# A change to a kernel

A Trainium2 kernel in raw Bass. Each change is traced through the code before it is run; then its result is given, and at the end why.

## The inputs

From the reference program:

~~~python
kernel_name = 'mk_xattn_ffn_d2_seqx_r4_27d458'
~~~

The reference program's inputs, by name, type and shape:

~~~text
x: float32 [8, 256, 256]
ctx_768: float32 [8, 256, 192]
L0_xattn_Wq: float32 [256, 512]
L0_xattn_Wk: float32 [192, 512]
L0_xattn_Wv: float32 [192, 512]
L0_xattn_Wo: float32 [512, 256]
L0_xattn_bo: float32 [256]
L0_ffn_ln1_w: float32 [256]
L0_ffn_ln1_b: float32 [256]
L0_ffn_w_qkv: float32 [256, 768]
L0_ffn_w_proj: float32 [256, 256]
L0_ffn_ln2_w: float32 [256]
L0_ffn_ln2_b: float32 [256]
L0_ffn_gate_w: float32 [256, 8]
L0_ffn_gate_b: float32 [8]
L0_ffn_w1: float32 [8, 256, 1024]
L0_ffn_w2: float32 [8, 1024, 256]
L1_xattn_Wq: float32 [256, 256]
L1_xattn_bq: float32 [256]
L1_xattn_Wk: float32 [192, 256]
L1_xattn_bk: float32 [256]
L1_xattn_Wv: float32 [192, 256]
L1_xattn_bv: float32 [256]
L1_ffn_router_W: float32 [256, 15]
L1_ffn_router_b: float32 [15]
L1_ffn_sW1: float32 [256, 256]
L1_ffn_sb1: float32 [256]
L1_ffn_sW2: float32 [256, 256]
L1_ffn_sb2: float32 [256]
L1_ffn_eW1: float32 [15, 256, 256]
L1_ffn_eb1: float32 [15, 256]
L1_ffn_eW2: float32 [15, 256, 256]
L1_ffn_eb2: float32 [15, 256]
~~~

## The kernel

This version passes the check below. Parts that the changes do not touch are left out, as marked.

~~~python
from contextlib import ExitStack
import concourse.bass as bass
from concourse import mybir
F32 = mybir.dt.float32
BF16 = mybir.dt.bfloat16
F16 = mybir.dt.float16
I32 = mybir.dt.int32
ALU = mybir.AluOpType
ACT = mybir.ActivationFunctionType
AX = mybir.AxisListType.X
P = 128
B, S, D = 8, 256, 256
NT = B * S // P
QT = S // P
KD = D // P
CP, KC = 96, 2
# ... lines 17 to 21 left out
E1, HID1, TOP1 = 15, 256, 3
# ... lines 23 to 26 left out
class Chain:
    def __init__(self, eng, sem, base):
        self.eng, self.sem, self.base, self.k = eng, sem, base, 0
    def done(self, ins):
        self.k += 1
        ins.then_inc(self.sem, 1)
    def wait(self):
        self.eng.wait_ge(self.sem, self.base + self.k)
def ge(eng, sem, value):
    if not isinstance(value, int) or value > 0:
        eng.wait_ge(sem, value)
# ... lines 38 to 40 left out
    def take(self, parts, *shape, dt=F32):
        n = 1
        for s in shape:
            n *= s
        w = n if dt in (F32, I32) else (n + 1) // 2
        v = self.region[0:parts, self.at:self.at + w]
        self.at += (w + 7) // 8 * 8
        assert self.at <= self.words, (self.at, self.words)
        if dt != F32:
            v = v.bitcast(dt)
        names = "abcd"[:len(shape)]
        if len(shape) > 1:
            v = v.rearrange("p (" + " ".join(names) + ") -> p " + " ".join(names), **dict(zip(names, shape)))
        return v
def tile2(t, b):
    return t[:, bass.ds(b * (QT * D), QT * D)]
def tile1(t, b, q):
    return t[:, bass.ds(b * (QT * D) + q * D, D)]
def layernorm(dve, ch, src, dst, ln, nth, done=None):
    stats, mv, var, rstd = ln["stats"], ln["mv"], ln["var"], ln["rstd"]
    for q in range(QT):
        ch.done(dve.bn_stats(stats[:, q, :], src(q)))
    ch.wait()
    dve.memset(ln["spare"], 0.0)
    for q in range(QT):
        ch.done(dve.bn_aggr(mv[:, q, :], stats[:, q, :]))
    ch.wait()
    dve.tensor_scalar(var, mv[:, :, 1], EPS, None, ALU.add).then_inc(ln["var_ready"], 1)
    dve.wait_ge(ln["rstd_ready"], nth + 1)
    for q in range(QT):
        ins = dve.tensor_scalar(dst(q), src(q), mv[:, q, 0:1], rstd[:, q:q + 1], ALU.subtract, ALU.mult)
        if done is None:
            ch.done(ins)
    if done is not None:
        ins.then_inc(done, 1)
LN_STEPS = 4
def ln_stats(dve, ln, src, nth):
    for q in range(QT):
        dve.bn_stats(ln["stats"][:, q, :], src(q)).then_inc(ln["own"], 1)
def ln_variance(dve, ln, nth):
    dve.wait_ge(ln["own"], nth * 4 + 2)
    dve.memset(ln["spare"], 0.0)
    for q in range(QT):
        dve.bn_aggr(ln["mv"][:, q, :], ln["stats"][:, q, :]).then_inc(ln["own"], 1)
    dve.wait_ge(ln["own"], nth * 4 + 4)
    dve.tensor_scalar(ln["var"], ln["mv"][:, :, 1], EPS, None, ALU.add).then_inc(ln["var_ready"], 1)
def ln_apply(dve, ln, src, dst, nth):
    dve.wait_ge(ln["rstd_ready"], nth + 1)
    for q in range(QT):
        ins = dve.tensor_scalar(dst(q), src(q), ln["mv"][:, q, 0:1], ln["rstd"][:, q:q + 1], ALU.subtract, ALU.mult)
    return ins
def ln_buffers(m, cv, tag):
    return dict(stats=cv.take(P, QT, 6), mv=cv.take(P, QT, 2), var=cv.take(P, QT), rstd=cv.take(P, QT),
                var_ready=m["sem"](tag + "var_ready"), rstd_ready=m["sem"](tag + "rstd_ready"), power=m["power"][:, :], spare=cv.take(P, 1), own=m["sem"](tag + "ln_own"))
def ln_power(pool, ln, nth):
    pool.wait_ge(ln["var_ready"], nth + 1)
    pool.tensor_tensor(ln["rstd"], ln["var"], ln["power"], ALU.pow).then_inc(ln["rstd_ready"], 1)
def build(nc, a, out):
    ctx = ExitStack()
    with ctx:
        def sb(name, shape, dt=F32):
            return ctx.enter_context(nc.sbuf_tensor(name, shape, dt))
        def sem(name):
            return ctx.enter_context(nc.semaphore(name))
# ... lines 105 to 115 left out
        m["ident"] = sb("ident", [P, P])
        m["power"] = sb("power", [P, QT])
# ... lines 118 to 125 left out
        m["psum"] = [ctx.enter_context(nc.psum_tensor(f"bank{i}", [P, 512], F32)) for i in range(8)]
# ... lines 127 to 134 left out
        m["sem"] = sem
# ... lines 136 to 215 left out
            dve.tensor_reduce(c["nmax"][:, h % 2, :], c["s_ps"][h % 2][:, :].rearrange("p (q k) -> p q k", q=QT),
                              AX, ALU.max, negate=True).then_inc(c["max_done"], 1)
# ... lines 218 to 222 left out
            dve.tensor_copy(c["pT"][:, 1, :, :].rearrange("p k q -> p (k q)"), c["pt_ps"][1][:, :])\
# ... lines 224 to 227 left out
def head_buffers(m, cv, heads, dv, tag):
    sem, ps = m["sem"], m["psum"]
    return dict(
        p=cv.take(P, 2, QT, S), pT=cv.take(P, 2, QT, S), v=cv.take(P, QT, heads, dv + 1),
        att=cv.take(P, QT, heads * dv), nmax=cv.take(P, 2, QT), rec=cv.take(P, 2, QT),
        s_ps=ps[0:2], pt_ps=ps[2:4], o_ps=ps[4:6], ident=m["ident"][:, :],
# ... lines 234 to 236 left out
        job=sem(tag + "job"), act_ev=sem(tag + "act_ev"), dve_ev=sem(tag + "dve_ev"),
        xn_ready=sem(tag + "xn_ready"), own=sem(tag + "own"), start=sem(tag + "start"))
def cross0(nc, a, m):
    cv = Carve(m["w2"], m["W1WORDS"])
    c = head_buffers(m, cv, H0, DH0, "c0_")
    wq = cv.take(P, KD, H0 * DH0)
    wk = cv.take(CP, KC, H0 * DH0)
    wv = cv.take(CP, KC, H0 * DH0)
    wo = cv.take(P, H0 * DH0 // P, D)
    bo = cv.take(P, D)
    ctxT = cv.take(CP, KC, S)
    xn = cv.take(P, QT, D)
    xb = cv.take(P, QT * D)
    xnT = cv.take(P, KD, S)
# ... lines 251 to 253 left out
    ln = ln_buffers(m, cv, "c0_")
    g = dict(heads=H0, dh=DH0, dv=DH0, rows=lambda h: (DH0 * (h % 2), h // 2))
    sem = m["sem"]
    x_in, wq_in, wkv_in, wo_in, ctx_in = (sem("c0_" + s) for s in ("x_in", "wq_in", "wkv_in", "wo_in", "ctx_in"))
    xb_ready = sem("c0_xb_ready")
    L = m["psum"][6:8]
    x, ident = m["x"], m["ident"]
    NJ, NA, ND = 10, 5, 5
    OWN = LN_STEPS + H0
    with nc.Block() as block:
        @block.sync
        def _(sp):
# ... lines 266 to 276 left out
            for name in ("wq", "wk", "wv", "wp", "ln1", "ln2", "ln2w", "ln2b", "gw", "gb"):
                src = a["s_" + name]
                if name in ("ln2w", "ln2b", "gb"):
                    src = src.partition_broadcast(P)
# ... lines 281 to 288 left out
        def _(pool):
# ... lines 290 to 311 left out
        def _(pe):
# ... lines 313 to 317 left out
            with pe.Fori(0, B) as b:
# ... lines 319 to 366 left out
                pe.wait_ge(c["act_ev"], NA * b + 5)
                pe.wait_ge(c["dve_ev"], ND * b + 5)
# ... lines 369 to 374 left out
        def _(act):
            act.wait_ge(c["start"], 4)
            with act.Fori(0, B) as b:
                act.wait_ge(c["job"], NJ * b + 1)
                act.copy(c["kT"][:, 0:2, :].rearrange("p m s -> p (m s)"), L[0][:, :]).then_inc(c["act_ev"], 1)
                act.wait_ge(c["job"], NJ * b + 3)
                act.copy(c["v"][:, 0, :, 0:DH0], L[0][:, :].rearrange("p (h w) -> p h w", h=H0)).then_inc(c["act_ev"], 1)
                act.wait_ge(c["job"], NJ * b + 5)
                act.copy(xnT.rearrange("p k s -> p (k s)"), L[0][:, :]).then_inc(c["act_ev"], 1)
                act.wait_ge(c["job"], NJ * b + 7)
                act.mul(c["qT"][:, 2:4, :].rearrange("p m s -> p (m s)"), L[0][:, :], DH0 ** -0.5).then_inc(c["act_ev"], 1)
                heads_act(act, c, g, b)
                act.wait_ge(c["job"], NJ * b + 8)
                act.copy(attT[:, 0:2, :].rearrange("p m s -> p (m s)"), L[1][:, :]).then_inc(c["act_ev"], 1)
        @block.vector
        def _(dve):
            dve.wait_ge(x_in, 16)
            dve.nop().then_inc(c["dve_ev"], 1)
            dve.wait_ge(c["start"], 4)
            with dve.Fori(0, B) as b:
                ch = Chain(dve, c["own"], b * OWN)
                layernorm(dve, ch, lambda q: tile1(x, b, q), lambda q: xn[:, q, :], ln, b, c["xn_ready"])
                dve.wait_ge(c["job"], NJ * b + 2)
                dve.tensor_copy(c["kT"][:, 2:4, :].rearrange("p m s -> p (m s)"), L[1][:, :]).then_inc(c["dve_ev"], 1)
                dve.wait_ge(c["job"], NJ * b + 4)
                dve.tensor_copy(c["v"][:, 1, :, 0:DH0], L[1][:, :].rearrange("p (h w) -> p h w", h=H0)).then_inc(c["dve_ev"], 1)
                dve.wait_ge(c["job"], NJ * b + 6)
                dve.tensor_scalar(c["qT"][:, 0:2, :].rearrange("p m s -> p (m s)"), L[1][:, :], DH0 ** -0.5, None,
                                  ALU.mult).then_inc(c["dve_ev"], 1)
                heads_dve(dve, ch, c, g, b)
                dve.wait_ge(c["job"], NJ * b + 9)
                dve.tensor_copy(attT[:, 2:4, :].rearrange("p m s -> p (m s)"), L[0][:, :]).then_inc(c["dve_ev"], 1)
                dve.wait_ge(c["job"], NJ * b + 10)
                dve.wait_ge(xb_ready, b + 1)
                dve.tensor_tensor(tile2(x, b), L[1][:, :], xb, ALU.add).then_inc(c["dve_ev"], 1)
                assert ch.k == OWN, ch.k
def self0_weights(m):
    cv = Carve(m["r"], m["RW"])
# ... lines 413 to 417 left out
def self0(nc, a, m):
    w = self0_weights(m)
    cv, cw = w["carve"], Carve(m["w2"], m["W1WORDS"])
    cw.at = m["W1WORDS"] // 2
    G, W = H1 // 2, DH1 + 1
    TERMS = 6
    p = cv.take(P, 2, QT, S)
    pT = cv.take(P, 4, QT * S)
# ... lines 426 to 430 left out
    xn, zT, attT = cv.take(P, QT, D), cv.take(P, KD, S), cv.take(P, KD, S)
    pool_spare = cv.take(P, 1)
    nmax, rec = cv.take(P, 2, QT), cv.take(P, 2, QT * G)
    z2T = attT
    qS, kS = cw.take(TERMS * DH1, H1, S, dt=BF16), cw.take(TERMS * DH1, H1, S, dt=BF16)
    qp, kp = [[cw.take(P, 2 * S, dt=BF16) for _ in range(3)] for _ in range(2)]
    rq, rk, y1, n2, tmp = cw.take(P, 2 * S), cw.take(P, 2 * S), cw.take(P, QT * D), cw.take(P, QT, D), cw.take(P, QT, D)
    sem = m["sem"]
    ln = [ln_buffers(m, cv, f"s0_ln{i}_") for i in range(3)]
    (s_full, max_done, exp_done, pt_full, pt_ev, p2_dve, p2_pool, o_done, att_done, rec_ready, ones_set,
     f_job, f_act, f_dve, f_pool, t_job, t_act, t_dve, y0_ready, xn_ready, n2_ready, x_added, t_pool) = (
        sem("s0_" + s) for s in (
# ... lines 443 to 445 left out
    q_out, k_out = sem("s0_q_out"), sem("s0_k_out")
    half_in = [sem(f"s0_half_in{i}") for i in range(2)]
    qD, kD = m["q_parts"], m["k_parts"]
    s_ps, pt_ps, o_ps, f_ps, t_ps = m["psum"][0:2], m["psum"][2:4], m["psum"][4:6], m["psum"][6], m["psum"][7]
    x, z, ident = m["x"], m["z"], m["ident"]
    lg = m["logits"][:, 0:NT * E0]
# ... lines 452 to 462 left out
    def pe_T(pe, b, h):
        ge(pe, exp_done, n * b + h + 1)
        ge(pe, pt_ev, n * b + h - 1)
        for kt in range(QT):
            for q in range(QT):
                at = kt * S + q * P
                ins = pe.transpose(pt_ps[h % 2][:, at:at + P], p[:, h % 2, q, kt * P:(kt + 1) * P], ident[:, :])
        ins.then_inc(pt_full, 1)
    def pe_PV(pe, b, par, h):
        if h == 0:
            ge(pe, f_act, 4 * b + 4)
# ... lines 474 to 477 left out
            ge(pe, p2_dve, (n // 2) * b + h // 2 + 1)
        else:
            ge(pe, p2_pool, (n // 2) * b + h // 2 + 1)
        for q in range(QT):
            o = o_ps[h // G][:, (q * G + h % G) * W:(q * G + h % G + 1) * W]
            k = 0
            for kt in range(QT):
                cols = slice(kt * S + q * P, kt * S + (q + 1) * P)
                for lhsT in (p1[:, h % 4, kt, q * P:(q + 1) * P, 1], p2[:, h % 4, cols]):
                    for v in (v1, v2):
                        ins = pe.matmul(o, lhsT, v[:, par, kt * H1 + h, :], start=(k == 0), stop=(k == 4 * QT - 1))
                        k += 1
# ... lines 490 to 496 stand in the diff
            for k in range(KD):
                for q in range(QT):
# ... lines 499 to 515 stand in the diff
                for k in range(KD):
                    ins = pe.matmul(f_ps[:, q * D:(q + 1) * D], zT[:, k, q * P:(q + 1) * P], w["wv"][:, k, :],
                                    start=(k == 0), stop=(k == KD - 1))
            ins.then_inc(f_job, 1)
        if tail and s == 6:
            ge(pe, att_done, 2 * t + 2)
            ge(pe, t_dve, 2 * t)
            for k in range(KD):
                for q in range(QT):
                    ins = pe.transpose(t_ps[:, k * S + q * P:k * S + (q + 1) * P],
                                       att[:, 1 - par, q, k * P:(k + 1) * P], ident[:, :])
            ins.then_inc(t_job, 1)
# ... lines 528 to 534 left out
        if tail and s == 13:
            ge(pe, n2_ready, t + 1)
            ge(pe, t_dve, 2 * t + 1)
            for k in range(KD):
                for q in range(QT):
                    ins = pe.transpose(t_ps[:, k * S + q * P:k * S + (q + 1) * P], n2[:, q, k * P:(k + 1) * P],
                                       ident[:, :])
# ... lines 542 to 549 left out
    def pe_turn(pe, b, par, front, heads, tail):
        for s in range(n):
            if heads:
                pe_S(pe, b, s)
            if s < LAG_T and tail:
                pe_T(pe, b - 1, n + s - LAG_T)
            if s >= LAG_T and heads:
                pe_T(pe, b, s - LAG_T)
            if s < LAG_PV and tail:
                pe_PV(pe, b - 1, 1 - par, n + s - LAG_PV)
            if s >= LAG_PV and heads:
                pe_PV(pe, b, par, s - LAG_PV)
            pe_side(pe, s, b, par, front, tail)
    def act_E(act, b, h):
        ge(act, max_done, n * b + h + 1)
        ge(act, pt_full, n * b + h - 1)
        for q in range(QT):
            ins = act.activation(p[:, h % 2, q, :], s_ps[h % 2][:, q * S:(q + 1) * S], ACT.Exp,
                                 bias=nmax[:, h % 2, q:q + 1])
        ins.then_inc(exp_done, 1)
    def act_C(act, b, h):
        ge(act, pt_full, n * b + h + 1)
        ge(act, o_done, n * b + h - 3)
# ... lines 573 to 593 stand in the diff
        if tail and s == 6:
            ge(act, t_job, 4 * t + 1)
            act.copy(attT.rearrange("p k s -> p (k s)"), t_ps[:, :]).then_inc(t_act, 1)
        if tail and s == 13:
            ge(act, t_job, 4 * t + 3)
            for k in range(KD):
                ins = act.activation(z2T[:, k, :], t_ps[:, k * S:(k + 1) * S], ACT.Identity,
                                     bias=w["ln2"][:, 1, k:k + 1], scale=w["ln2"][:, 0, k:k + 1])
            ins.then_inc(t_act, 1)
    def act_turn(act, b, par, front, heads, tail):
        for s in range(n):
            if s < LAG_T and tail:
                act_C(act, b - 1, n + s - LAG_T)
            if s >= LAG_T and heads:
                act_C(act, b, s - LAG_T)
            if heads:
                act_E(act, b, s)
            act_side(act, s, b, par, front, tail)
    def dve_M(dve, b, h):
        ge(dve, s_full, n * b + h + 1)
        dve.tensor_reduce(nmax[:, h % 2, :], s_ps[h % 2][:, :].rearrange("p (q k) -> p q k", q=QT),
                          AX, ALU.max, negate=True).then_inc(max_done, 1)
    def rest(eng, b, h, done):
        ge(eng, pt_ev, n * b + h + 1)
        eng.tensor_tensor(p2[:, h % 4, :], pT[:, h % 4, :], p1[:, h % 4, :, :, 1].rearrange("p k n -> p (k n)"),
                          ALU.subtract).then_inc(done, 1)
    def dve_F(dve, b, par, g):
        ge(dve, o_done, n * b + G * (g + 1))
        ge(dve, t_job, 4 * (b - 2) + 1)
        o = o_ps[g][:, 0:QT * G * W].rearrange("p (c w) -> p c w", w=W)
        dve.reciprocal(rec[:, g, :], o[:, :, DH1]).then_inc(rec_ready, 1)
        ge(dve, rec_ready, 2 * b + g + 1)
        for q in range(QT):
            ins = dve.tensor_tensor(att[:, par, q, g * P:(g + 1) * P].rearrange("p (h w) -> p h w", w=DH1),
                                    o[:, q * G:(q + 1) * G, 0:DH1],
                                    rec[:, g, q * G:(q + 1) * G].unsqueeze(2).to_broadcast([P, G, DH1]), ALU.mult)
        ins.then_inc(att_done, 1)
    def dve_side(dve, s, b, par, front, tail):
        f, t = b + 1, b - 1
# ... lines 633 to 657 stand in the diff
        if tail and s == 5:
            dve_F(dve, t, 1 - par, 1)
        if tail and s == 8:
            ge(dve, t_job, 4 * t + 2)
            ge(dve, x_added, t)
            dve.tensor_tensor(y1, t_ps[:, :], tile2(z, t), ALU.add).then_inc(t_dve, 1)
        if tail and s == 9:
            ge(dve, t_dve, 2 * t + 1)
            dve.memset(ln[1]["spare"], 0.0)
            ln_stats(dve, ln[2], lambda q: y1[:, q * D:(q + 1) * D], t)
        if tail and s == 10:
            ln_variance(dve, ln[2], t)
        if tail and s == 12:
            ge(dve, t_pool, 2 * t)
            ge(dve, t_job, 4 * t - 1)
            ln_apply(dve, ln[2], lambda q: y1[:, q * D:(q + 1) * D], lambda q: n2[:, q, :], t).then_inc(n2_ready, 1)
        if tail and s == 15:
            ge(dve, t_job, 4 * t + 4)
            dve.tensor_tensor(lg[:, bass.ds(t * (QT * E0), QT * E0)].rearrange("p (q e) -> p q e", q=QT),
                              t_ps[:, 0:QT * E0].rearrange("p (q e) -> p q e", q=QT),
                              w["gb"].unsqueeze(1).to_broadcast([P, QT, E0]), ALU.add).then_inc(t_dve, 1)
    def dve_turn(dve, b, par, front, heads, tail):
        for s in range(n):
            if heads:
                dve_M(dve, b, s)
            if s == 1 and tail:
                rest(dve, b - 1, n - 2, p2_dve)
            if s >= LAG_R and (s - LAG_R) % 2 == 0 and heads:
                rest(dve, b, s - LAG_R, p2_dve)
            if s == G + LAG_PV and heads:
                dve_F(dve, b, par, 0)
            dve_side(dve, s, b, par, front, tail)
    def pool_turn(pool, b, par, front, heads, tail):
        f, t = b + 1, b - 1
        for s in range(n):
            if s < LAG_R and (s - LAG_R) % 2 == 1 and tail:
                rest(pool, b - 1, n + s - LAG_R, p2_pool)
            if s >= LAG_R and (s - LAG_R) % 2 == 1 and heads:
# ... lines 696 to 705 stand in the diff
                ge(pool, f_pool, 4 * f + 2 * c + 1)
                pool.tensor_tensor(parts[2], r, parts[1], ALU.subtract).then_inc(f_pool, 1)
            if tail and s == 10:
                ge(pool, t_dve, 2 * t + 1)
                pool.tensor_tensor(tile2(x, t), tile2(x, t), y1, ALU.add).then_inc(x_added, 1)
            if tail and s == 11:
                ln_power(pool, ln[2], t)
            if tail and s == 13:
                ge(pool, n2_ready, t + 1)
                pool.tensor_tensor(tmp, n2, w["ln2w"].unsqueeze(1).to_broadcast([P, QT, D]), ALU.mult).then_inc(t_pool, 1)
                ge(pool, t_pool, 2 * t + 1)
                pool.tensor_tensor(tile2(z, t).rearrange("p (q d) -> p q d", q=QT), tmp,
                                   w["ln2b"].unsqueeze(1).to_broadcast([P, QT, D]), ALU.add).then_inc(t_pool, 1)
    def sp_front(sp, f, par):
        def out_q(i, at):
            ge(sp, *at)
            sp.dma_start(qD[par, i].rearrange("d g n -> (d g) n"), qp[i]).then_inc(q_out, 16)
        def out_k(i, lo, rep, at):
            ge(sp, *at)
            sp.dma_start(kD[par, lo:lo + rep].rearrange("r d g n -> (d g) r n"),
                         kp[i].unsqueeze(1).to_broadcast([P, rep, 2 * S])).then_inc(k_out, 16)
        out_q(0, (f_act, 4 * f + 2))
        out_k(0, 0, 3, (f_act, 4 * f + 3))
# ... lines 729 to 743 left out
    def turns(eng, turn):
        turn(eng, -1, 1, True, False, False)
        turn(eng, 0, 0, True, True, False)
        turn(eng, 1, 1, True, True, True)
        turn(eng, 2, 0, True, True, True)
        with eng.Fori(1, B // 2 - 1) as i:
            turn(eng, i * 2 + 1, 1, True, True, True)
            turn(eng, i * 2 + 2, 0, True, True, True)
        turn(eng, B - 1, 1, False, True, True)
        turn(eng, B, 0, False, False, True)
    with nc.Block() as block:
        @block.sync
        def _(sp):
# ... lines 757 to 765 left out
        def _(pool):
            pool.memset(v1.rearrange("p a g w -> p (a g) w")[:, :, DH1:W], 1.0).then_inc(ones_set, 1)
            pool.memset(v2.rearrange("p a g w -> p (a g) w")[:, :, DH1:W], 0.0).then_inc(ones_set, 1)
            pool.wait_ge(m["w_self_in"], 16 * NW)
            pool.wait_ge(m["zero_fill"], 16 * 6)
            pool.nop().then_inc(ones_set, 1)
            turns(pool, pool_turn)
        @block.tensor
        def _(pe):
            pe.wait_ge(ones_set, 3)
# ... lines 776 to 778 left out
        def _(act):
# ... lines 780 to 782 left out
        def _(dve):
            dve.wait_ge(ones_set, 3)
            dve.wait_ge(m["w_self_in"], 16 * NW)
            turns(dve, dve_turn)
def route(nc, a, m, which):
    E, top, tiles = (E0, 1, TILES0) if which == 0 else (E1, TOP1, TILES1)
    tag = f"r{which}_"
    cv = Carve(m["r"], m["RW"])
    if which == 0:
        cv.at = 4000
# ... lines 793 to 798 left out
    sem = m["sem"]
    own, oh_ready, rank_ready = sem(tag + "own"), sem(tag + "oh_ready"), sem(tag + "rank_ready")
    mask_in, slots_ready, sent = sem(tag + "mask_in"), sem(tag + "slots_ready"), sem(tag + "sent")
    lg = m["logits"][:, 0:NT * E].rearrange("p (t e) -> p t e", t=NT)
# ... lines 803 to 805 left out
    src = m["z"]
# ... lines 807 to 810 left out
    with nc.Block() as block:
        @block.sync
        def _(sp):
# ... lines 814 to 822 left out
        def _(pe):
# ... lines 824 to 832 left out
        def _(dve):
            ch = Chain(dve, own, 0)
# ... lines 835 to 891 left out
        if which == 1:
            @block.scalar
            def _(act):
# ... lines 895 to 897 left out
        def _(pool):
# ... lines 899 to 905 left out
def moe(nc, a, m, which):
# ... lines 907 to 911 left out
    cv = Carve(m["r"], m["RW"])
# ... lines 913 to 922 left out
    sem = m["sem"]
# ... lines 924 to 927 left out
    ps = m["psum"]
# ... lines 929 to 989 left out
    def load(sp, j, p):
        sp.dma_start(zt[:, p, :], zs[bass.ds(j * P, P), :]).then_inc(z_in[p], 16)
    def store(sp, j, p):
        sp.wait_ge(y_ready, j + 1)
        sp.dma_start(ys[bass.ds(j * P, P), :], y[:, p, :]).then_inc(y_out[p], 16)
    TURNS = (tiles - 3) // 2
    LEFT = tiles - 2 * TURNS
    with nc.Block() as block:
        @block.sync
        def _(sp):
# ... lines 1000 to 1021 left out
        def _(pe):
# ... lines 1023 to 1054 left out
        def _(act):
# ... lines 1056 to 1071 left out
        def _(dve):
# ... lines 1073 to 1078 left out
            with dve.Fori(1, TURNS) as i:
# ... lines 1080 to 1087 left out
def join0(nc, a, m):
    cv = Carve(m["w1"], m["W1WORDS"])
    got = cv.take(P, NT, D)
    sem = m["sem"]
    row_in, joined = sem("j0_row_in"), sem("j0_joined")
    with nc.Block() as block:
        @block.gpsimd
        def _(pool):
            for t in range(NT):
                pool.indirect_dma_start(got[:, t, :], None, m["ys0"],
                                        bass.IndirectOffsetOnAxis(m["slots"][:, 0, t:t + 1], 0)).then_inc(row_in, 16)
        @block.vector
        def _(dve):
            dve.wait_ge(row_in, 16 * NT)
            dve.tensor_tensor(m["x"][:, :], m["x"][:, :], got.rearrange("p t d -> p (t d)"), ALU.add).then_inc(joined, 1)
def cross1(nc, a, m):
# ... lines 1104 to 1277 stand in the diff
    b2 = cv.take(E1 + 1, D)
    cwT = cv.take(E1 + 1, NT, P)
    sem = m["sem"]
    row_in, b_in, cw_full, cwT_ready, bias_full, joined, stored = (
        sem("j1_" + s) for s in ("row_in", "b_in", "cw_full", "cwT_ready", "bias_full", "joined", "stored"))
    ps, x = m["psum"], m["x"]
    with nc.Block() as block:
        @block.sync
        def _(sp):
            sp.dma_start(b2, a["b2"]).then_inc(b_in, 16)
            for b in range(B):
                sp.wait_ge(joined, (QT * TOP1) * (b + 1))
                sp.dma_start(out[:, b * QT * D:(b + 1) * QT * D], tile2(x, b)).then_inc(stored, 16)
            sp.wait_ge(stored, 16 * B)
        @block.gpsimd
        def _(pool):
            for t in range(NT):
                for k in range(TOP1):
                    pool.indirect_dma_start(got[:, k, t, :], None, m["ys1"],
                                            bass.IndirectOffsetOnAxis(m["slots"][:, k, t:t + 1], 0)).then_inc(row_in, 16)
        @block.tensor
        def _(pe):
            for j in range(4):
                for t in range(4):
                    ins = pe.transpose(ps[j][0:E1 + 1, t * P:(t + 1) * P], m["cw"][:, 4 * j + t, :], m["ident"][:, :])
# ... lines 1303 to 1312 left out
        def _(act):
            for j in range(4):
                act.wait_ge(cw_full, j + 1)
                act.copy(cwT[:, 4 * j:4 * j + 4, :].rearrange("p t s -> p (t s)"), ps[j][0:E1 + 1, :]).then_inc(cwT_ready, 1)
        @block.vector
        def _(dve):
            own = sem("j1_own")
            for b in range(B):
                dve.wait_ge(bias_full, b + 1)
                dve.tensor_tensor(tile2(x, b), tile2(x, b), ps[4 + b % 4][:, :], ALU.add).then_inc(own, 1)
                dve.wait_ge(own, b + 1)
                dve.wait_ge(row_in, 16 * NT * TOP1)
                for k in range(TOP1):
                    for q in range(QT):
# ... lines 1327 to 1329 left out
                        dve.scalar_tensor_tensor(x[:, t * D:(t + 1) * D], got[:, k, t, :], m["top_p"][:, k, t:t + 1],
                                                 x[:, t * D:(t + 1) * D], ALU.mult, ALU.add).then_inc(joined, 1)
# ... lines 1332 to 1383 left out
~~~

## The check

Each version is built for the chip and then run in the instruction-level simulator with its race detector on. The run must end, and the outputs must be finite and agree with the reference within bounds. A version can fail by a data race, a semaphore race, a deadlock, NaN or inf, wrong values, a read of memory that it has not written, or a refusal by the build. The simulator fills memory that was never written with NaN and refuses most reads of bytes that still belong to an earlier tile.

## Change 1, to the kernel above

~~~diff
--- before.py
+++ after.py
@@ -490,7 +490,7 @@
         ins.then_inc(o_done, 1)
     def pe_side(pe, s, b, par, front, tail):
         f, t = b + 1, b - 1
-        if front and s == 4:
+        if front and s == 5:
             ge(pe, xn_ready, f + 1)
             ge(pe, f_act, 4 * f)
             ge(pe, f_dve, 3 * f)
@@ -499,17 +499,17 @@
                     ins = pe.transpose(f_ps[:, k * S + q * P:k * S + (q + 1) * P], xn[:, q, k * P:(k + 1) * P],
                                        ident[:, :])
             ins.then_inc(f_job, 1)
-        if front and s in (5, 7):
-            ge(pe, f_act, 4 * f + (1 if s == 5 else 2))
-            if s == 7:
+        if front and s in (6, 8):
+            ge(pe, f_act, 4 * f + (1 if s == 6 else 2))
+            if s == 8:
                 ge(pe, f_dve, 3 * f + 1)
-            wt = w["wq"] if s == 5 else w["wk"]
+            wt = w["wq"] if s == 6 else w["wk"]
             for i in range(2):
                 for k in range(KD):
                     ins = pe.matmul(f_ps[:, i * S:(i + 1) * S], wt[:, k, i * P:(i + 1) * P], zT[:, k, :],
                                     start=(k == 0), stop=(k == KD - 1))
             ins.then_inc(f_job, 1)
-        if front and s == 9:
+        if front and s == 10:
             ge(pe, f_act, 4 * f + 3)
             ge(pe, f_dve, 3 * f + 2)
             for q in range(QT):
@@ -573,21 +573,21 @@
         act.copy(pT[:, h % 4, :], pt_ps[h % 2][:, :]).then_inc(pt_ev, 1)
     def act_side(act, s, b, par, front, tail):
         f, t = b + 1, b - 1
-        if front and s == 4:
+        if front and s == 5:
             ge(act, f_job, 4 * f + 1)
             for k in range(KD):
                 ins = act.activation(zT[:, k, :], f_ps[:, k * S:(k + 1) * S], ACT.Identity,
                                      bias=w["ln1"][:, 1, k:k + 1], scale=w["ln1"][:, 0, k:k + 1])
             ins.then_inc(f_act, 1)
-        if front and s == 5:
+        if front and s == 6:
             ge(act, f_job, 4 * f + 2)
             ge(act, q_out, 48 * f)
             act.mul(qp[0], f_ps[:, :], DH1 ** -0.5).then_inc(f_act, 1)
-        if front and s == 7:
+        if front and s == 8:
             ge(act, f_job, 4 * f + 3)
             ge(act, k_out, 48 * f)
             act.copy(kp[0], f_ps[:, :]).then_inc(f_act, 1)
-        if front and s == 9:
+        if front and s == 10:
             ge(act, f_job, 4 * f + 4)
             ge(act, o_done, n * (f - 1))
             act.copy(v1[:, 1 - par, :, 0:DH1], f_ps[:, :].rearrange("p (g w) -> p g w", w=DH1)).then_inc(f_act, 1)
@@ -633,25 +633,25 @@
         if front and s == 0:
             ln_stats(dve, ln[0], lambda q: tile1(x, f, q), f)
             ln_variance(dve, ln[0], f)
-        if front and s == 1:
+        if front and s == 2:
             ln_apply(dve, ln[0], lambda q: tile1(x, f, q), lambda q: tile1(z, f, q), f).then_inc(y0_ready, 1)
             ge(dve, y0_ready, f + 1)
             dve.memset(ln[1]["spare"], 0.0)
             ln_stats(dve, ln[1], lambda q: tile1(z, f, q), f)
-        if front and s == 2:
+        if front and s == 3:
             ln_variance(dve, ln[1], f)
-        if front and s == 3:
+        if front and s == 4:
             ge(dve, f_job, 4 * f - 3)
             ln_apply(dve, ln[1], lambda q: tile1(z, f, q), lambda q: xn[:, q, :], f).then_inc(xn_ready, 1)
-        if front and s == 5:
+        if front and s == 6:
             ge(dve, f_act, 4 * f + 2)
             ge(dve, f_pool, 4 * f - 2)
             dve.scalar_tensor_tensor(rq, f_ps[:, :], DH1 ** -0.5, qp[0], ALU.mult, ALU.subtract).then_inc(f_dve, 1)
-        if front and s == 7:
+        if front and s == 8:
             ge(dve, f_act, 4 * f + 3)
             ge(dve, f_pool, 4 * f)
             dve.tensor_tensor(rk, f_ps[:, :], kp[0], ALU.subtract).then_inc(f_dve, 1)
-        if front and s == 9:
+        if front and s == 10:
             ge(dve, f_act, 4 * f + 4)
             dve.tensor_tensor(v2[:, 1 - par, :, 0:DH1], f_ps[:, :].rearrange("p (g w) -> p g w", w=DH1),
                               v1[:, 1 - par, :, 0:DH1], ALU.subtract).then_inc(f_dve, 1)
@@ -696,10 +696,10 @@
                 rest(pool, b, s - LAG_R, p2_pool)
             if front and s == 0:
                 ln_power(pool, ln[0], f)
-            if front and s == 2:
+            if front and s == 3:
                 ln_power(pool, ln[1], f)
-            if front and s in (6, 8):
-                r, parts, c = (rq, qp, 0) if s == 6 else (rk, kp, 1)
+            if front and s in (7, 9):
+                r, parts, c = (rq, qp, 0) if s == 7 else (rk, kp, 1)
                 ge(pool, f_dve, 3 * f + c + 1)
                 pool.tensor_tensor(pool_spare, m["power"][:, 0:1], m["power"][:, 0:1], ALU.mult)
                 pool.tensor_copy(parts[1], r).then_inc(f_pool, 1)
@@ -1104,174 +1104,206 @@
     cv = Carve(m["w2"], m["W1WORDS"])
     wq, wk, wv = cv.take(P, KD, D), cv.take(CP, KC, D), cv.take(CP, KC, D)
     sw1, sw2, rw = cv.take(P, KD, D), cv.take(P, KD, D), cv.take(P, KD, E1)
-    bqk, bv, rb, sb1 = cv.take(P, 2, KD), cv.take(P, D), cv.take(P, E1), cv.take(P, KD)
-    ctxT, xn, xnT = cv.take(CP, KC, S), cv.take(P, QT, D), cv.take(P, KD, S)
+    bqk, bqs, bv, rb, sb1 = cv.take(P, 2, KD), cv.take(P, KD), cv.take(P, D), cv.take(P, E1), cv.take(P, KD)
+    ctxT, xn, xnT, n3 = cv.take(CP, 2, KC, S), cv.take(P, QT, D), cv.take(P, KD, S), cv.take(P, QT, D)
     qT, kT, v = cv.take(P, KD, S), cv.take(P, KD, S), cv.take(P, QT, D + 1)
     p, pT, x3T, shT = cv.take(P, QT, S), cv.take(P, QT, S), cv.take(P, KD, S), cv.take(P, KD, S)
-    nmax, rec = cv.take(P, QT), cv.take(P, QT)
-    x3 = cv.take(P, QT, D)
-    ln = ln_buffers(m, cv, "c1_")
+    nmax, rec, spare, pool_spare = cv.take(P, QT), cv.take(P, QT), cv.take(P, 1), cv.take(P, 1)
+    ln = [ln_buffers(m, cv, f"c1_ln{i}_") for i in range(2)]
     sem = m["sem"]
-    (job, act_ev, dve_ev, own, xn_ready, w_in, ctx_in, start, x_ready) = (sem("c1_" + s) for s in (
-        "job", "act_ev", "dve_ev", "own", "xn_ready", "w_in", "ctx_in", "start", "x_ready"))
+    (kvq_job, att_job, ffn_job, kvq_act, att_act, ffn_act, kvq_dve, att_max, rec_ready, x3_ready, ffn_dve, xn_ready,
+     n3_ready, z_kept, ones_set, w_in) = (sem("c1_" + s) for s in (
+         "kvq_job", "att_job", "ffn_job", "kvq_act", "att_act", "ffn_act", "kvq_dve", "att_max", "rec_ready", "x3_ready",
+         "ffn_dve", "xn_ready", "n3_ready", "z_kept", "ones_set", "w_in"))
+    ctx_in = [sem(f"c1_ctx_in{i}") for i in range(2)]
     m["r1_shifted"], m["r1_exp"] = sem("r1_shifted"), sem("r1_exp")
     ps, ident, x, z = m["psum"], m["ident"], m["x"], m["z"]
+    s_ps, pt_ps, o_ps, kq_ps, vl_ps, xy_ps, xh_ps = ps[0], ps[1], ps[2:4], ps[4], ps[5], ps[6], ps[7]
     lg = m["logits"][:, 0:NT * E1]
-    NJ, NA, ND = 11, 7, 3
-    OWN = 2 * LN_STEPS + 1 + QT
-    n3_ready, z_kept = sem("c1_n3_ready"), sem("c1_z_kept")
+    def transposes(pe, bank, src):
+        for k in range(KD):
+            for q in range(QT):
+                ins = pe.transpose(bank[:, k * S + q * P:k * S + (q + 1) * P], src[:, q, k * P:(k + 1) * P], ident[:, :])
+        return ins
+    def product(pe, bank, width, lhsT, rhs, n):
+        for i in range(2):
+            for k in range(n):
+                ins = pe.matmul(bank[:, i * width:(i + 1) * width], lhsT(i, k), rhs(i, k), start=(k == 0), stop=(k == n - 1))
+        return ins
+    def tile(t, i):
+        return t[:, i * P:(i + 1) * P]
+    def pe_turn(pe, b, par, first, second, third):
+        f, t = b + 1, b - 1
+        cx = ctxT[:, 1 - par]
+        if second:
+            ge(pe, kvq_act, 3 * b + 3)
+            ge(pe, att_act, 2 * b - 1)
+            product(pe, s_ps, S, lambda q, k: tile(qT[:, k], q), lambda q, k: kT[:, k, :], KD).then_inc(att_job, 1)
+        if first:
+            ge(pe, ctx_in[1 - par], 16 * ((f - (1 - par)) // 2) + 16 if isinstance(f, int) else 8 * (f - (1 - par)) + 16)
+            ge(pe, kvq_act, 3 * f)
+            product(pe, kq_ps, S, lambda i, k: tile(wk[:, k], i), lambda i, k: cx[:, k, :], KC).then_inc(kvq_job, 1)
+        if third:
+            ge(pe, n3_ready, t + 1)
+            ge(pe, ffn_act, 2 * t)
+            transposes(pe, xh_ps, n3).then_inc(ffn_job, 1)
+        if second:
+            ge(pe, att_act, 2 * b + 1)
+            transposes(pe, pt_ps, p).then_inc(att_job, 1)
+        if third:
+            ge(pe, ffn_act, 2 * t + 1)
+            ge(pe, kvq_dve, b + 1 if second else b)
+            product(pe, vl_ps, E1, lambda q, k: tile(x3T[:, k], q), lambda q, k: rw[:, k, :], KD).then_inc(ffn_job, 1)
+            product(pe, xh_ps, S, lambda i, k: tile(sw1[:, k], i), lambda i, k: x3T[:, k, :], KD).then_inc(ffn_job, 1)
+        if first:
+            ge(pe, xn_ready, f + 1)
+            ge(pe, ffn_dve, 2 * (b - 1))
+            transposes(pe, xy_ps, xn).then_inc(kvq_job, 1)
+        if second:
+            ge(pe, att_act, 2 * b + 2)
+            ge(pe, kvq_dve, b + 1)
+            ge(pe, x3_ready, b)
+            for q in range(QT):
+                for kt in range(QT):
+                    ins = pe.matmul(o_ps[q][:, 0:D + 1], tile(pT[:, kt], q), v[:, kt, :], start=(kt == 0), stop=(kt == QT - 1))
+            ins.then_inc(att_job, 1)
+        if first:
+            ge(pe, ffn_dve, 2 * b - 1)
+            product(pe, vl_ps, D, lambda q, k: tile(cx[:, k], q), lambda q, k: wv[:, k, :], KC).then_inc(kvq_job, 1)
+            ge(pe, kvq_act, 3 * f + 2)
+            product(pe, kq_ps, S, lambda i, k: tile(wq[:, k], i), lambda i, k: xnT[:, k, :], KD).then_inc(kvq_job, 1)
+        if third:
+            ge(pe, ffn_act, 2 * t + 2)
+            if first:
+                ge(pe, kvq_act, 3 * f + 2)
+            product(pe, xy_ps, D, lambda q, k: tile(shT[:, k], q), lambda q, k: sw2[:, k, :], KD).then_inc(ffn_job, 1)
+    def act_turn(act, b, par, first, second, third):
+        f, t = b + 1, b - 1
+        if second:
+            ge(act, att_max, b + 1)
+            ge(act, att_job, 3 * b - 1)
+            for q in range(QT):
+                ins = act.activation(p[:, q, :], s_ps[:, q * S:(q + 1) * S], ACT.Exp, bias=nmax[:, q:q + 1])
+            ins.then_inc(att_act, 1)
+        if first:
+            ge(act, kvq_job, 4 * f + 1)
+            for i in range(KD):
+                ins = act.activation(kT[:, i, :], kq_ps[:, i * S:(i + 1) * S], ACT.Identity, bias=bqk[:, 1, i:i + 1])
+            ins.then_inc(kvq_act, 1)
+        if third:
+            ge(act, ffn_job, 4 * t + 1)
+            act.copy(x3T.rearrange("p k s -> p (k s)"), xh_ps[:, :]).then_inc(ffn_act, 1)
+        if second:
+            ge(act, att_job, 3 * b + 2)
+            act.copy(pT.rearrange("p k s -> p (k s)"), pt_ps[:, :]).then_inc(att_act, 1)
+        if third:
+            ge(act, ffn_job, 4 * t + 3)
+            for i in range(KD):
+                ins = act.activation(shT[:, i, :], xh_ps[:, i * S:(i + 1) * S], ACT.Relu, bias=sb1[:, i:i + 1])
+            ins.then_inc(ffn_act, 1)
+        if first:
+            ge(act, kvq_job, 4 * f + 2)
+            act.copy(xnT.rearrange("p k s -> p (k s)"), xy_ps[:, :]).then_inc(kvq_act, 1)
+            ge(act, kvq_job, 4 * f + 4)
+            for i in range(KD):
+                ins = act.activation(qT[:, i, :], kq_ps[:, i * S:(i + 1) * S], ACT.Identity, bias=bqs[:, i:i + 1],
+                                     scale=D ** -0.5)
+            ins.then_inc(kvq_act, 1)
+    def dve_turn(dve, b, par, first, second, third):
+        f, t = b + 1, b - 1
+        if second:
+            ge(dve, att_job, 3 * b + 1)
+            dve.tensor_reduce(nmax, s_ps[:, :].rearrange("p (q k) -> p q k", q=QT), AX, ALU.max, negate=True)\
+               .then_inc(att_max, 1)
+        if first:
+            ln_stats(dve, ln[0], lambda q: tile1(x, f, q), f)
+            ln_variance(dve, ln[0], f)
+            ge(dve, kvq_job, 4 * f - 2)
+            ln_apply(dve, ln[0], lambda q: tile1(x, f, q), lambda q: xn[:, q, :], f).then_inc(xn_ready, 1)
+        if third:
+            ge(dve, ffn_job, 4 * t + 2)
+            dve.tensor_tensor(lg[:, bass.ds(t * (QT * E1), QT * E1)].rearrange("p (q e) -> p q e", q=QT),
+                              vl_ps[:, 0:QT * E1].rearrange("p (q e) -> p q e", q=QT),
+                              rb.unsqueeze(1).to_broadcast([P, QT, E1]), ALU.add).then_inc(ffn_dve, 1)
+        if second:
+            ge(dve, att_job, 3 * b + 3)
+            for q in range(QT):
+                ins = dve.reciprocal(rec[:, q:q + 1], o_ps[q][:, D:D + 1])
+            ins.then_inc(rec_ready, 1)
+            ge(dve, rec_ready, b + 1)
+            for q in range(QT):
+                ins = dve.scalar_tensor_tensor(tile1(x, b, q), o_ps[q][:, 0:D], rec[:, q:q + 1], tile1(x, b, q),
+                                               ALU.mult, ALU.add)
+            ins.then_inc(x3_ready, 1)
+            ge(dve, x3_ready, b + 1)
+            dve.memset(spare, 0.0)
+            ln_stats(dve, ln[1], lambda q: tile1(x, b, q), b)
+            ln_variance(dve, ln[1], b)
+        if first:
+            ge(dve, kvq_job, 4 * f + 3)
+            dve.tensor_tensor(v[:, :, 0:D], vl_ps[:, :].rearrange("p (q d) -> p q d", q=QT),
+                              bv.unsqueeze(1).to_broadcast([P, QT, D]), ALU.add).then_inc(kvq_dve, 1)
+        if second:
+            ge(dve, z_kept, b)
+            ge(dve, ffn_job, 4 * b - 3)
+            ln_apply(dve, ln[1], lambda q: tile1(x, b, q), lambda q: n3[:, q, :], b).then_inc(n3_ready, 1)
+        if third:
+            ge(dve, ffn_job, 4 * t + 4)
+            dve.tensor_tensor(tile2(x, t), xy_ps[:, :], tile2(x, t), ALU.add).then_inc(ffn_dve, 1)
+    def pool_turn(pool, b, par, first, second, third):
+        if first:
+            ln_power(pool, ln[0], b + 1)
+        if second:
+            ln_power(pool, ln[1], b)
+            ge(pool, n3_ready, b + 1)
+            pool.tensor_tensor(pool_spare, m["power"][:, 0:1], m["power"][:, 0:1], ALU.mult)
+            pool.tensor_copy(tile2(z, b), n3.rearrange("p q d -> p (q d)")).then_inc(z_kept, 1)
+    def turns(eng, turn):
+        turn(eng, -1, 1, True, False, False)
+        turn(eng, 0, 0, True, True, False)
+        turn(eng, 1, 1, True, True, True)
+        turn(eng, 2, 0, True, True, True)
+        with eng.Fori(1, B // 2 - 1) as i:
+            turn(eng, i * 2 + 1, 1, True, True, True)
+            turn(eng, i * 2 + 2, 0, True, True, True)
+        turn(eng, B - 1, 1, False, True, True)
+        turn(eng, B, 0, False, False, True)
     with nc.Block() as block:
         @block.sync
         def _(sp):
-            for dst, name in ((wk, "wk1"), (wv, "wv1"), (wq, "wq1"), (bqk, "bqk1"), (sw1, "sw1"), (sw2, "sw2"), (rw, "rw"), (sb1, "sb1")):
+            for dst, name in ((wk, "wk1"), (wv, "wv1"), (wq, "wq1"), (bqk, "bqk1"), (sw1, "sw1"), (sw2, "sw2"), (rw, "rw"),
+                              (sb1, "sb1")):
                 sp.dma_start(dst, a[name]).then_inc(w_in, 16)
             sp.dma_start(bv, a["bv1"].partition_broadcast(P)).then_inc(w_in, 16)
             sp.dma_start(rb, a["rb"].partition_broadcast(P)).then_inc(w_in, 16)
-            sp.dma_start(ctxT, a["ctxT"][0]).then_inc(ctx_in, 16)
+            for f in range(2):
+                sp.dma_start(ctxT[:, f], a["ctxT"][f]).then_inc(ctx_in[f], 16)
             n = E1 * KD * HID1
             sp.dma_start(m["w1"][:, 0:n], a["ew1"]).then_inc(m["we_in"], 16)
             sp.dma_start(m["w1"][:, n:2 * n], a["ew2"]).then_inc(m["we_in"], 16)
-            with sp.Fori(0, B - 1) as b:
-                sp.wait_ge(job, NJ * b + 2)
-                sp.dma_start(ctxT, a["ctxT"][bass.ds(b + 1, 1)].rearrange("o p k s -> (o p) k s")).then_inc(ctx_in, 16)
+            with sp.Fori(0, B // 2 - 1) as i:
+                for par in range(2):
+                    sp.wait_ge(kvq_job, i * 8 + (4 * par + 3))
+                    sp.dma_start(ctxT[:, par], a["ctxT"][bass.ds(i * 2 + (par + 2), 1)].rearrange("o p k s -> (o p) k s"))\
+                      .then_inc(ctx_in[par], 16)
         @block.gpsimd
         def _(pool):
-            pool.memset(v[:, :, D:D + 1], 1.0).then_inc(start, 1)
-            with pool.Fori(0, B) as b:
-                ln_power(pool, ln, 2 * b)
-                ln_power(pool, ln, 2 * b + 1)
-                pool.wait_ge(n3_ready, b + 1)
-                pool.tensor_copy(tile2(z, b), xn.rearrange("p q d -> p (q d)")).then_inc(z_kept, 1)
+            pool.memset(v[:, :, D:D + 1], 1.0).then_inc(ones_set, 1)
+            turns(pool, pool_turn)
         @block.tensor
         def _(pe):
             pe.wait_ge(w_in, 160)
-            pe.wait_ge(start, 1)
-            with pe.Fori(0, B) as b:
-                pe.wait_ge(ctx_in, 16 * b + 16)
-                for i in range(KD):
-                    for k in range(KC):
-                        ins = pe.matmul(ps[0][:, i * S:(i + 1) * S], wk[:, k, i * P:(i + 1) * P], ctxT[:, k, :],
-                                        start=(k == 0), stop=(k == KC - 1))
-                ins.then_inc(job, 1)
-                pe.wait_ge(dve_ev, ND * b + 1)
-                for q in range(QT):
-                    for k in range(KC):
-                        ins = pe.matmul(ps[1][:, q * D:(q + 1) * D], ctxT[:, k, q * P:(q + 1) * P], wv[:, k, :],
-                                        start=(k == 0), stop=(k == KC - 1))
-                ins.then_inc(job, 1)
-                pe.wait_ge(xn_ready, b + 1)
-                for k in range(KD):
-                    for q in range(QT):
-                        ins = pe.transpose(ps[2][:, k * S + q * P:k * S + (q + 1) * P], xn[:, q, k * P:(k + 1) * P],
-                                           ident[:, :])
-                ins.then_inc(job, 1)
-                pe.wait_ge(act_ev, NA * b + 2)
-                for i in range(KD):
-                    for k in range(KD):
-                        ins = pe.matmul(ps[3][:, i * S:(i + 1) * S], wq[:, k, i * P:(i + 1) * P], xnT[:, k, :],
-                                        start=(k == 0), stop=(k == KD - 1))
-                ins.then_inc(job, 1)
-                pe.wait_ge(act_ev, NA * b + 3)
-                for q in range(QT):
-                    for k in range(KD):
-                        ins = pe.matmul(ps[4][:, q * S:(q + 1) * S], qT[:, k, q * P:(q + 1) * P], kT[:, k, :],
-                                        start=(k == 0), stop=(k == KD - 1))
-                ins.then_inc(job, 1)
-                pe.wait_ge(act_ev, NA * b + 4)
-                for kt in range(QT):
-                    for q in range(QT):
-                        ins = pe.transpose(ps[5][:, kt * S + q * P:kt * S + (q + 1) * P], p[:, q, kt * P:(kt + 1) * P],
-                                           ident[:, :])
-                ins.then_inc(job, 1)
-                pe.wait_ge(act_ev, NA * b + 5)
-                pe.wait_ge(dve_ev, ND * b + 2)
-                for q in range(QT):
-                    for kt in range(QT):
-                        ins = pe.matmul(ps[6 + q][:, 0:D + 1], pT[:, kt, q * P:(q + 1) * P], v[:, kt, :],
-                                        start=(kt == 0), stop=(kt == QT - 1))
-                ins.then_inc(job, 1)
-                pe.wait_ge(n3_ready, b + 1)
-                for k in range(KD):
-                    for q in range(QT):
-                        ins = pe.transpose(ps[0][:, k * S + q * P:k * S + (q + 1) * P], xn[:, q, k * P:(k + 1) * P],
-                                           ident[:, :])
-                ins.then_inc(job, 1)
-                pe.wait_ge(act_ev, NA * b + 6)
-                for q in range(QT):
-                    for k in range(KD):
-                        ins = pe.matmul(ps[1][:, q * E1:(q + 1) * E1], x3T[:, k, q * P:(q + 1) * P], rw[:, k, :],
-                                        start=(k == 0), stop=(k == KD - 1))
-                ins.then_inc(job, 1)
-                for i in range(KD):
-                    for k in range(KD):
-                        ins = pe.matmul(ps[2][:, i * S:(i + 1) * S], sw1[:, k, i * P:(i + 1) * P], x3T[:, k, :],
-                                        start=(k == 0), stop=(k == KD - 1))
-                ins.then_inc(job, 1)
-                pe.wait_ge(act_ev, NA * b + 7)
-                for q in range(QT):
-                    for k in range(KD):
-                        ins = pe.matmul(ps[3][:, q * D:(q + 1) * D], shT[:, k, q * P:(q + 1) * P], sw2[:, k, :],
-                                        start=(k == 0), stop=(k == KD - 1))
-                ins.then_inc(job, 1)
+            pe.wait_ge(ones_set, 2)
+            turns(pe, pe_turn)
         @block.scalar
         def _(act):
             act.wait_ge(w_in, 160)
-            with act.Fori(0, B) as b:
-                act.wait_ge(job, NJ * b + 1)
-                for i in range(KD):
-                    ins = act.activation(kT[:, i, :], ps[0][:, i * S:(i + 1) * S], ACT.Identity, bias=bqk[:, 1, i:i + 1])
-                ins.then_inc(act_ev, 1)
-                act.wait_ge(job, NJ * b + 3)
-                act.copy(xnT.rearrange("p k s -> p (k s)"), ps[2][:, :]).then_inc(act_ev, 1)
-                act.wait_ge(job, NJ * b + 4)
-                for i in range(KD):
-                    ins = act.activation(qT[:, i, :], ps[3][:, i * S:(i + 1) * S], ACT.Identity, bias=bqk[:, 0, i:i + 1])
-                ins.then_inc(act_ev, 1)
-                act.wait_ge(start, b + 2)
-                for q in range(QT):
-                    ins = act.activation(p[:, q, :], ps[4][:, q * S:(q + 1) * S], ACT.Exp, bias=nmax[:, q:q + 1],
-                                         scale=D ** -0.5)
-                ins.then_inc(act_ev, 1)
-                act.wait_ge(job, NJ * b + 6)
-                act.copy(pT.rearrange("p k s -> p (k s)"), ps[5][:, :]).then_inc(act_ev, 1)
-                act.wait_ge(job, NJ * b + 8)
-                act.copy(x3T.rearrange("p k s -> p (k s)"), ps[0][:, :]).then_inc(act_ev, 1)
-                act.wait_ge(job, NJ * b + 10)
-                for i in range(KD):
-                    ins = act.activation(shT[:, i, :], ps[2][:, i * S:(i + 1) * S], ACT.Relu, bias=sb1[:, i:i + 1])
-                ins.then_inc(act_ev, 1)
+            act.mul(bqs, bqk[:, 0, :], D ** -0.5).then_inc(ones_set, 1)
+            turns(act, act_turn)
         @block.vector
         def _(dve):
             dve.wait_ge(w_in, 160)
-            dve.nop().then_inc(dve_ev, 1)
-            with dve.Fori(0, B) as b:
-                ch = Chain(dve, own, OWN * b)
-                layernorm(dve, ch, lambda q: tile1(x, b, q), lambda q: xn[:, q, :], ln, 2 * b, xn_ready)
-                dve.wait_ge(job, NJ * b + 2)
-                dve.tensor_tensor(v[:, :, 0:D], ps[1][:, :].rearrange("p (q d) -> p q d", q=QT),
-                                  bv.unsqueeze(1).to_broadcast([P, QT, D]), ALU.add).then_inc(dve_ev, 1)
-                dve.wait_ge(job, NJ * b + 5)
-                ch.done(dve.tensor_reduce(rec, ps[4][:, :].rearrange("p (q k) -> p q k", q=QT), AX, ALU.max))
-                ch.wait()
-                dve.tensor_scalar(nmax, rec, -(D ** -0.5), None, ALU.mult).then_inc(start, 1)
-                dve.wait_ge(job, NJ * b + 7)
-                for q in range(QT):
-                    ch.done(dve.reciprocal(rec[:, q:q + 1], ps[6 + q][:, D:D + 1]))
-                ch.wait()
-                for q in range(QT):
-                    ins = dve.scalar_tensor_tensor(x3[:, q, :], ps[6 + q][:, 0:D], rec[:, q:q + 1], tile1(x, b, q),
-                                                   ALU.mult, ALU.add)
-                ins.then_inc(x_ready, 1)
-                dve.wait_ge(x_ready, b + 1)
-                layernorm(dve, ch, lambda q: x3[:, q, :], lambda q: xn[:, q, :], ln, 2 * b + 1, n3_ready)
-                dve.wait_ge(job, NJ * b + 9)
-                dve.tensor_tensor(lg[:, bass.ds(b * (QT * E1), QT * E1)].rearrange("p (q e) -> p q e", q=QT),
-                                  ps[1][:, 0:QT * E1].rearrange("p (q e) -> p q e", q=QT),
-                                  rb.unsqueeze(1).to_broadcast([P, QT, E1]), ALU.add).then_inc(dve_ev, 1)
-                dve.wait_ge(job, NJ * b + 11)
-                dve.tensor_tensor(tile2(x, b), ps[3][:, :], x3.rearrange("p q d -> p (q d)"), ALU.add).then_inc(dve_ev, 1)
-                dve.wait_ge(z_kept, b + 1)
-                assert ch.k == OWN, ch.k
+            turns(dve, dve_turn)
 def join1(nc, a, m, out):
     cv = Carve(m["w2"], m["W1WORDS"])
     got = cv.take(P, TOP1, NT, D)
~~~

### Trace

1. Hunks in order.
 - self0 `pe_side`: front steps 4, 5, 7, 9 become 5, 6, 8, 10 (f_ps, xn, zT, f_job).
 - `act_side`: the same shift (zT, qp, kp, v1, f_act).
 - `dve_side`: 1, 2, 3, 5, 7, 9 become 2, 3, 4, 6, 8, 10 (z, xn, rq, rk, v2, f_dve).
 - `pool_turn`: 2 becomes 3, and 6, 8 become 7, 9 (ln[1], qp, kp, f_pool).
 - cross1: serial loop replaced by a three-stage pipeline. New are bqs, double ctxT, n3, two ln sets, spare and pool_spare; banks s_ps=0, pt_ps=1, o_ps=2,3, kq_ps=4, vl_ps=5, xy_ps=6, xh_ps=7; and sixteen named semaphores plus ctx_in[0..1].

2. self0: can the shift make a cycle? The chain for f is DVE s3 variance, Pool s3 power, DVE s4 xn, PE s5, ACT s5, PE s6, ACT s6, DVE s6, Pool s7, PE s8, ACT s8, DVE s8, Pool s9, PE s10, ACT s10, DVE s10. Each wait names the same or an earlier step. At s=6 and s=8 front precedes tail in the printed code on PE, ACT and DVE. DVE s5 `dve_F(dve, t, 1 - par, 1)` waits only for PV of t, issued by PE in its early steps. No cycle appears in the printed lines.

3. self0 reuse: f_ps is rewritten at s5 after `f_act, 4 * f` and `f_dve, 3 * f`. xn is rewritten after `f_job, 4 * f - 3`. v1 keeps `o_done, n * (f - 1)`. These values count increments, not steps, so the shift leaves them correct. The left-out lines of `sp_front` cannot be judged.

4. Space in w2, words per partition: weights 5*512+32=2592; bqk..sb1 8+8+256+16+8=296; ctxT 1024 and xn, xnT, n3 1536; qT, kT, v 512+512+520; p, pT, x3T, shT 2048; small 32; ln 2*48. Total 9168. w1 takes 2*15*2*256=15360 words of expert weights, and W1WORDS is the bound used with both, so room exists.

5. Start-up: ten loads give w_in 160. ones_set reaches 2 from Pool's memset and ACT's `act.mul(bqs, ...)`. Is bqs read on ACT with no wait? ACT first waits kvq_job 1, which PE gives only after `pe.wait_ge(ones_set, 2)`. That covers the bqs write.

6. ctxT: f=0 goes to half 0 (turn -1, par 1) and f=1 to half 1. The SP loop runs i=0..2, waiting 8i+4par+3, which is 4f+3 for f=2i+par: the V product, last reader. For f=2 PE waits ctx_in[0] at 32; for f=4, 8*4+16=48. These match, with one semaphore per half.

7. First trips. Turn -1: K gives kvq_job 1, xn transposes 2, V 3, Q 4; kvq_act goes 1, 2, 3; kvq_dve 1. Turn 0: S waits kvq_act 3, K(1) waits 3, PV waits att_act 2, kvq_dve 1. Turn 1: n3 transposes wait n3_ready 1, logits wait ffn_act 1 and kvq_dve 2. V(2) waits ffn_dve 1, given by the DVE logits add, placed before DVE's wait for PV. All proceed.

8. Middle turn b=4 (f=5, t=3). s_ps: S waits att_act 7, exp(3). nmax(4) follows att_job 13, itself after that wait. p: ACT waits att_job 11, transposes(3). kq_ps: K waits kvq_act 15, Q waits 17. vl_ps: logits wait kvq_dve 5, V waits ffn_dve 7. o_ps: PV waits x3_ready 4. xh_ps: ffn_act 6, then 7. n3: z_kept 4 and ffn_job 13, transposes(3). xy_ps: xn transposes wait ffn_dve 6, the x add of tile 2; sw2 then waits kvq_act 17. kT, qT, xnT, v and x3T are overwritten only after a later PE job than their last reader, and the Trainium skill's TensorE page states matmuls complete in program order.

9. Operands: GpSimd touches only SBUF (rstd, n3, z, pool_spare). `scalar_tensor_tensor` takes one tensor from PSUM and x from SBUF. Products occupy at most 512 fp32 columns, one bank. Nothing illegal is visible.

10. Last turns: is every bank guard still present where `first` is false? For xy_ps, the guard against DVE's previous read is `ge(pe, ffn_dve, 2 * (b - 1))`, which stands inside `if first:`. The other ffn_dve wait, before V, is also inside `if first:`. Turns 7 and 8 therefore have no ffn_dve wait.

11. Turn 7 (t=6): sw2(6) writes bank 6 after DVE's x add(5), last instruction of DVE turn 6? PE waits att_act 15; exp(7) waits att_max 8; that increment comes from the DVE reduction opening turn 7, behind x add(5) on DVE's in-order queue. Indirectly ordered.

12. Turn 8 (t=7): sw2(7) writes bank 6. Its last reader is x add(6), `dve.tensor_tensor(tile2(x, t), xy_ps[:, :], ...)`, in DVE turn 7 after `ge(dve, ffn_job, 4 * t + 4)` = 28, giving ffn_dve 14. PE's waits in turn 8 are n3_ready 8, ffn_act 14, ffn_act 15, kvq_dve 8, ffn_act 16. In DVE turn 7, `ln_apply(...)...then_inc(n3_ready, 1)` stands before x add(6), so n3_ready 8 does not cover it. kvq_dve 8 came in turn 6. ffn_act 15 and 16 come from ACT copies waiting ffn_job 29 and 31, both PE increments. `second` is false, so there is no att_max or x3_ready chain.

13. Could Pool or DVE close it otherwise? Pool's z_kept is waited on only by DVE. DVE logits(7) follows x add(6), but PE never waits on its ffn_dve 15. Thus sw2(7)'s write and x add(6)'s read of xy_ps have no ordering path. In time the read likely finishes earlier, since transposes, copies, logits, sw1 and relu intervene, but that is not a dependency. The Trainium skill's PSUM page requires semaphore guarding by bank and quadrant.

14. The same test on the other banks in turn 8: vl_ps is last read by logits(6), before the n3_ready 8 increment on DVE, so it is covered; xh_ps is covered by ffn_act 14. Bank 6 is alone.

15. Weighing: values, space and progress look sound. The missing path in the drained turn should be reported as a race on PSUM bank 6 if detection goes by ordering; detection by actual overlap might let it through. The forecast is a data race.

Verdict before the run: it fails with a data race (chance of passing: 23 in 100).

### Result

The version failed with a data race.

~~~text
PsumBankConflict: PSUM bank conflict (core 0): PE WRITE(bank6) and the earlier DVE READ(bank6) both use PSUM bank 6, partitions 0-31, and nothing orders them: the earlier instruction is DVE instruction #1105 and engine PE is only synchronized with DVE instructions through #1104.
Prior Instruction I-8295 : DVE TensorTensor wait:S[c1_ffn_job]>=28 out=[dt.float32@x_all_set+3072:[[4096, 128], [1, 512]]] in=[dt.float32@bank6_set:[[512, 128], [1, 512]], dt.float32@x_all_set+3072:[[4096, 128], [1, 512]]] op=AluOpType.add  update:S[c1_ffn_dve]++1
Current Instruction I-7759 :  PE Matmult wait:S[c1_ffn_act]>=16 out=[dt.float32@bank6_set:[[512, 128], [1, 256]]] in=[dt.float32@w2_all_set+2048:[[16384, 128], [1, 256]], dt.float32@w2_all_set+8528:[[16384, 128], [1, 128]]] start_tensor_calc=True stop_tensor_calc=False tile_size=(128, 128) tile_position=(0, 0) 
~~~

## Trying a fix

Step 12 found this fault: PE's `ffn_act` wait at 16 identifies `sw2(7)`, and DVE's `ffn_job` wait at 28 identifies `x add(6)`, both on bank6. The drained turn needs `ffn_dve` at 14, which is `2 * t`, before `sw2`; turns with `first` already have it.

~~~diff
--- before.py
+++ after.py
@@ -1177,4 +1177,6 @@
             if first:
                 ge(pe, kvq_act, 3 * f + 2)
+            else:
+                ge(pe, ffn_dve, 2 * t)
             product(pe, xy_ps, D, lambda q, k: tile(shT[:, k], q), lambda q, k: sw2[:, k, :], KD).then_inc(ffn_job, 1)
     def act_turn(act, b, par, first, second, third):
~~~

The wait is for 12 in turn 7 and 14 in turn 8, reached by x add(5) and x add(6), whose own waits need only sw2 of the same earlier tiles. No cycle follows, and every `ffn_dve` increment comes from DVE in order. The other banks stay guarded in both drained turns. What remains is a later fault in left-out lines or a value error that the race hid. Chance of passing: 88 in 100.

The patched version passed the check.

The run confirms that the wait before the last turn's `sw2` product orders bank 6, and that no later fault was hidden. The patch cures the fault; the patched version was not run on a chip. It asks for 12 in turn 7 too, where the order already held indirectly, so that wait adds a direct guard without a new ordering. No part of the change is given up. No run tested the self0 shift alone, so those hunks are not proven separately.

## Why change 1 failed

The deciding rule comes from the check's message: a read of a PSUM bank by one engine and the next write by another of that bank in the same 32-partition group need a dependency path, whatever the likely timing.

Before the change, cross1 was a serial loop. The next tile's `pe.wait_ge(xn_ready, b + 1)` stood before its write of that product's bank, and DVE raised `xn_ready` only after the previous tile's x add.

On a chip, the Trainium skill's PSUM page says the hardware neither arbitrates nor stalls on a collision. Several PE and ACT steps separate the accesses, so whether they would overlap is not run.

The trace in hindsight. The forecast was right. Steps 12 and 13 decided it: the first set the PE waits of turn 8 against DVE's order, the second ruled out the other paths. Three slips change nothing. Step 1 counts all sixteen named semaphores as new, but `w_in`, `xn_ready`, `n3_ready` and `z_kept` were in the serial version too. Step 2 says `dve_F` "waits only for PV of t"; it also waits `ge(dve, t_job, 4 * (b - 2) + 1)` and `rec_ready`. Step 12 says "15 and 16 come from ACT copies"; 16 is the Relu activation. Step 4 inferred room from the unprinted `W1WORDS`; the message's row of 16384 covers its 9168 words. Step 3 left `sp_front` open, and the patched version passed with it as it stands. The result settles the doubt in step 15: this check reports missing ordering.

To carry over. When a serial loop becomes a staged pipeline, walk the drain turns with the stage flags off and find, for each PSUM bank still written, a wait or a chain of waits that covers its last reader; a guard under another stage's flag is gone there.
